# A change to a kernel

A Trainium2 kernel in Tile. Each change is traced through the code before it is run; then its result is given, and at the end why.

## The inputs

From the reference program:

~~~python
kernel_name = 'mk_conv_attn_hybrid_d4_conv_nchw128_5daa79'
~~~

The reference program's inputs, by name, type and shape:

~~~text
x: float32 [4, 128, 48, 48]
L0_conv_ln1_g: float32 [128]
L0_conv_ln1_b: float32 [128]
L0_conv_in_proj_w: float32 [512, 128]
L0_conv_conv_w: float32 [256, 1, 3, 3]
L0_conv_conv_b: float32 [256]
L0_conv_x_proj_w: float32 [4, 40, 256]
L0_conv_dt_w: float32 [4, 256, 8]
L0_conv_dt_b: float32 [4, 256]
L0_conv_A_logs: float32 [4, 256, 16]
L0_conv_Ds: float32 [4, 256]
L0_conv_outn_g: float32 [256]
L0_conv_outn_b: float32 [256]
L0_conv_out_proj_w: float32 [128, 256]
L1_conv_w_off: float32 [27, 128, 3, 3]
L1_conv_b_off: float32 [27]
L1_conv_weight: float32 [128, 128, 3, 3]
L1_conv_gamma: float32 [128]
L1_conv_beta: float32 [128]
L1_conv_run_mean: float32 [128]
L1_conv_run_var: float32 [128]
L2_attn_tok_W: float32 [128, 128]
L2_attn_tok_b: float32 [128]
L2_attn_ln1_g: float32 [8, 128]
L2_attn_ln1_b: float32 [8, 128]
L2_attn_Wq: float32 [8, 128, 128]
L2_attn_bq: float32 [8, 128]
L2_attn_Wk: float32 [8, 128, 128]
L2_attn_bk: float32 [8, 128]
L2_attn_Wv: float32 [8, 128, 128]
L2_attn_bv: float32 [8, 128]
L2_attn_Wo: float32 [8, 128, 128]
L2_attn_bo: float32 [8, 128]
L2_attn_ln2_g: float32 [8, 128]
L2_attn_ln2_b: float32 [8, 128]
L2_attn_W1: float32 [8, 128, 512]
L2_attn_b1: float32 [8, 512]
L2_attn_W2: float32 [8, 512, 128]
L2_attn_b2: float32 [8, 128]
L2_attn_proj: float32 [8, 44, 16]
L2_attn_enc_lin_W: float32 [128, 10]
L2_attn_enc_lin_b: float32 [10]
L2_attn_dec_lin_W: float32 [10, 128]
L2_attn_dec_lin_b: float32 [128]
L2_ffn_gate_w: float32 [64, 128]
L2_ffn_gate_b: float32 [64]
L2_ffn_weight1: float32 [64, 129, 512]
L2_ffn_weight2: float32 [64, 513, 128]
L3_attn_qkv_w: float32 [384, 128]
L3_attn_qkv_b: float32 [384]
L3_attn_out_w: float32 [128, 128]
L3_attn_out_b: float32 [128]
L3_ffn_gate_w: float32 [64, 128]
L3_ffn_gate_b: float32 [64]
L3_ffn_weight1: float32 [64, 129, 512]
L3_ffn_weight2: float32 [64, 513, 128]
~~~

## The kernel

This version passes the check below. Parts that the changes do not touch are left out, as marked.

~~~python
from contextlib import ExitStack
import numpy as np
import concourse.bass as bass
import concourse.tile as tile
from concourse import mybir
from concourse.masks import make_identity
F32 = mybir.dt.float32
I32 = mybir.dt.int32
AF = mybir.ActivationFunctionType
ALU = mybir.AluOpType
AX = mybir.AxisListType
PSUM = bass.MemoryType.PSUM
DRAM = bass.MemoryType.DRAM
P = 128
NB = 4
C = 128
HW = 48
L = HW * HW
NT = L // P
BLK = 384
NBLK = L // BLK
G3 = BLK // P
DI = 256
ND = DI // P
NS = 16
NR = 8
NK = 4
CH = 768
NCH = L // CH
TAPS = 9
TW = HW + 3
TROWS = TW * TW
NOFF = 3 * TAPS
NL = 8
NH2 = 8
DH2 = 16
NF = 44
DFF = 512
LAT = 10
FCH = -(-NH2 * NF // P)
VW = DH2 + 1
EPSF = 1e-4
NE = 64
HID = 512
NHC = HID // P
TOPK = 8
EG = 4
QC = P // EG
NH3 = 4
DH3 = C // NH3
NP3 = NH3 // 2
NEG = -1.0e30
ORDERED = set(
    getattr(mybir.EngineType, e) for e in ("PE", "Activation", "DVE", "Pool")
)
class Env:
    def __init__(self, ctx, tc):
        self.tc, self.nc = tc, tc.nc
        nc = self.nc
        self.const = ctx.enter_context(tc.tile_pool(name="const", bufs=1))
        self.ident = self.const.tile([P, P], F32, name="ident")
        make_identity(nc, self.ident)
        self.ones_row = self.const.tile([1, P], F32, name="ones_row")
        nc.vector.memset(self.ones_row, 1.0)
        self.half = self.const.tile([P, NB * NT], F32, name="half")
        nc.vector.memset(self.half, -0.5)
def layer0(env, dr, io, table, offs):
    with ExitStack() as ctx:
        _layer0(ctx, env, dr, io, table, offs)
PIECES = [
    (k, c if k < 2 else NCH - 1 - c, c) for k in (0, 2, 1, 3) for c in range(NCH)
# ... lines 72 to 77 stand in the diff
def _layer0(ctx, env, dr, io, table, offs):
    nc, tc, ident = env.nc, env.tc, env.ident
    cp = ctx.enter_context(tc.tile_pool(name="l0c", bufs=1))
    wp = ctx.enter_context(tc.tile_pool(name="l0w", bufs=1))
    sp = ctx.enter_context(tc.tile_pool(name="l0s", bufs=2))
    ps = ctx.enter_context(tc.tile_pool(name="l0p", bufs=2, space=PSUM))
    pf = ctx.enter_context(tc.tile_pool(name="l0f", bufs=1, space=PSUM))
    pu = ctx.enter_context(tc.tile_pool(name="l0u", bufs=1, space=PSUM))
    py = ctx.enter_context(tc.tile_pool(name="l0y", bufs=1, space=PSUM))
    def load(name, shape):
# ... lines 88 to 94 stand in the diff
    ipT = load("l0_ipT", [P, 2 * DI])
    cw = load("l0_cw", [P, ND, TAPS])
    cb = load("l0_cb", [P, ND])
    xpT = load("l0_xpT", [P, ND, NK, NR + 2 * NS])
    dtT = load("l0_dtT", [NR, NK, DI])
    dtb = load("l0_dtb", [P, ND, NK])
    A = load("l0_Al", [P, ND, NK, NS])
    Ds = load("l0_Ds", [P, ND, NK])
    og = load("l0_og", [P, ND])
    ob = load("l0_ob", [P, ND])
    opT = load("l0_opT", [P, ND, C])
    woT = load("l1_woT", [P, TAPS, NOFF])
    bo = load("l1_bo", [NOFF, 1])
    one = cp.tile([P, 1], F32, name="one")
    nc.vector.memset(one, 1.0)
    nc.scalar.activation(A, A, AF.Exp)
    nc.vector.tensor_scalar_mul(A, A, -1.0)
    dsum = cp.tile([P, ND], F32, name="dsum")
    nc.vector.reduce_sum(dsum, Ds, axis=AX.X)
    diag = cp.tile([P, ND, TAPS, P], F32, name="diag")
    for d in range(ND):
        for t in range(TAPS):
            nc.vector.tensor_scalar_mul(diag[:, d, t, :], ident, cw[:, d, t : t + 1])
    pads = [cp.tile([P, HW + 2, HW + 2], F32, name=f"pad{d}") for d in range(ND)]
    for pad in pads:
        nc.gpsimd.memset(pad, 0.0)
# ... lines 121 to 131 stand in the diff
    b0 = py.tile([P, CT], F32, name="b0")
    def rows_of(pad, j):
        return pad[:, 1 + 8 * j : 9 + 8 * j, 1 : 1 + HW]
    def taps(pp, weights, pad, r, lo, hi):
        for t in range(lo, hi):
            nc.tensor.matmul(
                pp,
                weights[:, t, :],
                pad[:, 4 * r + t // 3 : 4 * r + t // 3 + 4, t % 3 : t % 3 + HW],
                start=t == 0,
                stop=t == TAPS - 1,
            )
    def by_row(a):
        return a.rearrange("p (r w) -> p r w", w=HW)
    def standardise(x):
        mv = sp.tile([P, G3, nc.vector.BN_AGGR_DIM], F32, name="mv")
        s6 = sp.tile([P, G3, nc.vector.BN_STATS_DIM], F32, name="s6")
        rstd = sp.tile([P, G3], F32, name="rstd")
        def first():
            for g in range(G3):
                nc.vector.bn_stats(out=s6[:, g, :], in_=x[:, g, :])
                nc.vector.bn_aggr(out=mv[:, g, :], in_=s6[:, g, :])
            nc.vector.tensor_scalar_add(rstd, mv[:, :, 1], 1e-5)
            nc.gpsimd.tensor_tensor(rstd, rstd, env.half[:, :G3], ALU.pow)
        def second():
            for g in range(G3):
                nc.vector.scalar_tensor_tensor(
                    x[:, g, :],
                    x[:, g, :],
                    mv[:, g, 0:1],
                    rstd[:, g : g + 1].to_broadcast([P, x.shape[2]]),
                    op0=ALU.subtract,
                    op1=ALU.mult,
                )
        return first, second
    class Image:
        def __init__(self, b):
            self.b = b
            self.xn = dr.tile([P, L], F32, name="xn", bufs=2)
            self.y = dr.tile([P, ND, L], F32, name="yd", bufs=2)
            self.tok = dr.tile([L, C], F32, name="tok", bufs=2)
    def before(im, j):
        cols = bass.ts(j, BLK)
        t = {}
        def fetch():
            t["xb"] = sp.tile([P, BLK], F32, name="xb")
            nc.sync.dma_start(t["xb"], io["x"][im.b][:, cols])
        def turn():
            t["pt"] = pt = psum(P, G3, C)
            for g in range(G3):
                nc.tensor.transpose(pt[:, g, :], t["xb"][:, bass.ts(g, P)], ident)
        def turned():
            t["xt"] = sp.tile([P, G3, C], F32, name="xt")
            nc.scalar.copy(t["xt"], t.pop("pt"))
            t["first"], t["second"] = standardise(t["xt"])
        def back():
            t["pt"] = pt = psum(P, BLK)
            for g in range(G3):
                nc.tensor.transpose(pt[:, bass.ts(g, P)], t["xt"][:, g, :], ident)
        def normed():
            t["xn"] = sp.tile([P, BLK], F32, name="xn")
            nc.scalar.activation(t["xn"], t.pop("pt"), AF.Identity, bias=ln_b, scale=ln_g)
            nc.sync.dma_start(im.xn[:, cols], t["xn"])
        def project(d):
            t["pp"] = psum(P, BLK)
            nc.tensor.matmul(t["pp"], ipT[:, bass.ts(d, P)], t["xn"], start=True, stop=True)
        def padded(d):
            nc.vector.tensor_copy(rows_of(pads[d], j), by_row(t.pop("pp")))
        return [
            fetch,
            turn,
            turned,
            lambda: t["first"](),
            lambda: t["second"](),
            back,
            normed,
            lambda: project(0),
            lambda: (padded(0), project(1)),
            lambda: padded(1),
        ]
    def convolve(d, r):
        t = {}
        def third(i):
            if i == 0:
                t["pp"] = psum(P, HB)
            taps(t["pp"], diag[:, d], pads[d], r, 3 * i, 3 * i + 3)
        def out():
            nc.scalar.activation(
                u_hw[:, d, bass.ts(r, HB)], t.pop("pp"), AF.Identity, bias=cb[:, d : d + 1]
            )
        return [lambda: third(0), lambda: third(1), lambda: third(2), out]
    def activate():
        for d in range(ND):
            nc.scalar.activation(u_hw[:, d, :], u_hw[:, d, :], AF.Silu)
        nc.scalar.preload_act_table_set(EXP_LN)
    def columns(d, i):
        w = slice(i * (CH // HW), (i + 1) * (CH // HW))
        nc.gpsimd.tensor_copy(
            u_wh[:, d, bass.ts(i, CH)].rearrange("p (w h) -> p w h", h=HW),
# ... lines 231 to 241 stand in the diff
        for a in lists:
            if out:
                last, head = out.pop(), a[0]
                out.append(lambda last=last, head=head: (last(), head()))
                a = a[1:]
# ... lines 247 to 253 stand in the diff
            self.im, self.k, self.c, self.ci = im, k, c, ci
            self.at = c * CH
            self.ct = 0 if k < 2 else CH - CT
            self.cv = CT if k < 2 else 0
    def prepare(x, before_it):
        k, at = x.k, x.at
        t = {}
        def u(d, lo, n):
            return (u_wh if k % 2 else u_hw)[:, d, at + lo : at + lo + n]
        def project(s):
            if s == 0:
                t["xd"] = sp.tile([NR + 2 * NS, CH], F32, name="xd", bufs=1)
            t["pp"] = pu.tile([NR + 2 * NS, BLK], F32, name="pu", tag="pu")
            for d in range(ND):
                nc.tensor.matmul(
                    t["pp"],
                    xpT[:, d, k, :],
                    u(d, s * BLK, BLK),
                    start=d == 0,
                    stop=d == ND - 1,
                )
        def projected(s):
            nc.scalar.copy(t["xd"][:, bass.ts(s, BLK)], t.pop("pp"))
            if s == CH // BLK - 1:
                x.rows = dr.tile([NS, CH], F32, name="rows", bufs=2)
                nc.sync.dma_start(x.rows, t["xd"][NR : NR + NS, :])
        def tokens():
            n = NR + 2 * NS
            t["bc"] = pu.tile([P, TPC, n], F32, name="pu", tag="pu")
            for m in range(TPC):
                nc.tensor.transpose(t["bc"][:, m, :], t["xd"][:, bass.ts(m, P)], ident[:n, :n])
        def by_token():
            x.bc = sp.tile([P, TPC, 2 * NS], F32, name="bct")
            nc.vector.tensor_copy(x.bc, t.pop("bc")[:, :, NR:])
        def raw(s, d):
            t["pp"] = pu.tile([P, BLK], F32, name="pu", tag="pu")
            nc.tensor.matmul(
                t["pp"],
                dtT[:, k, bass.ts(d, P)],
                t["xd"][:NR, bass.ts(s, BLK)],
# ... lines 294 to 296 left out
        def parts(s, d):
            if s == 0 and d == 0:
                x.delta = sp.tile([P, ND, CH], F32, name="delta")
                t["e"] = sp.tile([P, ND, CH], F32, name="e", bufs=1)
            sub = bass.ts(s, BLK)
            bias = dtb[:, d, k : k + 1]
            pp = t.pop("pp")
# ... lines 304 to 307 left out
        def rounded(d):
            if d == 0:
                x.du = sp.tile([P, ND, CH], F32, name="du")
            nc.vector.scalar_tensor_tensor(
# ... lines 312 to 314 left out
                one.to_broadcast([P, CH]),
# ... lines 316 to 326 left out
        def inputs(d):
            nc.vector.tensor_mul(x.du[:, d, :], x.delta[:, d, :], u(d, 0, CH))
        def turn():
            t["pp"] = pu.tile([P, CT // P, P], F32, name="pu", tag="pu")
# ... lines 331 to 334 left out
        def turned():
            x.duT = sp.tile([P, CT // P, P], F32, name="duT")
            nc.scalar.copy(x.duT, t.pop("pp"))
        def carry():
            x.before = before_it if x.ci else None
            if x.ci < NCH - 1:
                x.carry = sp.tile([P, ND, NS], F32, name="carry")
# ... lines 342 to 381 left out
    def row(x, n):
        x.rB = x.__dict__.get("rB", {})
        x.rB[n] = sp.tile([P, CH], F32, name="rB", bufs=3)
        nc.sync.dma_start(x.rB[n], x.rows[n : n + 1, :].to_broadcast([P, CH]))
    def decay(x, n, d):
        dA = sp.tile([P, CH], F32, name=f"dA{d}")
        x.__dict__.setdefault("dA", {})[n, d] = dA
        nc.scalar.activation(dA, x.delta[:, d, :], AF.Exp, scale=A[:, d, x.k, n : n + 1])
    def times_b(x, n, engine):
        if engine is nc.gpsimd:
            h = sp.tile([P, ND, CH], F32, name="h", bufs=HBUF)
            x.__dict__.setdefault("h", {})[n] = h
            own = slice(x.ct, x.ct + CT)
            nc.gpsimd.tensor_mul(h[:, 1, own], x.du[:, 1, own], x.rB[n][:, own])
        elif engine is nc.vector:
            own = slice(x.cv, x.cv + CH - CT)
            b = x.rB.pop(n)[:, own].unsqueeze(1).to_broadcast([P, ND, CH - CT])
            nc.vector.tensor_mul(x.h[n][:, :, own], x.du[:, :, own], b)
        else:
# ... lines 401 to 408 left out
            del x.dB[n]
    def scan(x, n, d, part=None):
        h, da = x.h[n][:, d, :], x.dA[n, d]
        b, first = h, 0.0
        if x.before is not None:
            first = x.before.carry[:, d, n : n + 1]
        if part == 0:
            own = slice(x.ct, x.ct + CT)
            h, da, b = h[:, own], da[:, own], b0
        elif part == 1:
            own = slice(x.cv, x.cv + CH - CT)
            i = CT - 1 if x.k < 2 else CH - CT
            first = h[:, i : i + 1]
            h, da = h[:, own], da[:, own]
# ... lines 423 to 426 left out
        if part != 0:
            del x.dA[n, d]
    def keep(x, n):
        if x.ci < NCH - 1:
            end = CH - 1 if x.k < 2 else 0
            nc.gpsimd.tensor_copy(x.carry[:, :, n : n + 1], x.h[n][:, :, end : end + 1])
    def turn(x, n, q):
        tt = ps.tile([P, 2, DI], F32, name="ps", tag="ps")
# ... lines 435 to 439 left out
        for m in range(2):
            hs = sp.tile([P, DI], F32, name="hs", bufs=6)
            x.__dict__.setdefault("hs", {})[n, q, m] = hs
            nc.scalar.activation(
                hs, tt[:, m, :], AF.Copy, scale=x.bc[:, 2 * q + m, NS + n : NS + n + 1]
            )
    def back(x, n, q):
        for m in range(2):
            hs = x.hs.pop((n, q, m))
            for d in range(ND):
                nc.tensor.matmul(
                    yp[:, q, (2 * d + m) * P : (2 * d + m + 1) * P],
                    hs[:, bass.ts(d, P)],
                    ident,
                    is_transpose=True,
                    start=n == 0 and m == 0 and d == 0,
                    stop=n == NS - 1 and m == 1 and d == ND - 1,
                )
        if q == TPC // 2 - 1:
            del x.h[n]
    def take(x, q):
        if q == 0:
            x.ys = sp.tile([P, ND, CH], F32, name="ys", bufs=1)
        nc.scalar.copy(
            x.ys[:, :, q * 2 * P : (q + 1) * 2 * P],
            yp[:, q, :].rearrange("p (d f) -> p d f", d=ND),
        )
    def collect(x, d):
        src = x.ys[:, d, :]
        if x.k % 2:
            w0 = x.c * (CH // HW)
            dst = y[:, d, :].rearrange("p (h w) -> p w h", w=HW)
            dst = dst[:, w0 : w0 + CH // HW, :]
            src = src.rearrange("p (w h) -> p w h", h=HW)
        else:
            dst = y[:, d, x.at : x.at + CH]
        if x.k == 0:
            nc.vector.scalar_tensor_tensor(
                dst,
                u_hw[:, d, x.at : x.at + CH],
                dsum[:, d : d + 1],
                src,
                op0=ALU.mult,
                op1=ALU.add,
            )
        else:
            nc.vector.tensor_add(dst, dst, src)
        if (x.k, x.c, x.ci) == PIECES[-1] and d == ND - 1:
            nc.sync.dma_start(x.im.y, y)
    def after(im, j):
# ... lines 490 to 500 stand in the diff
            for g in range(g0, g1):
                for d in range(ND):
                    nc.tensor.transpose(
                        pt[:, g - g0, bass.ts(d, P)], t["yb"][:, d, bass.ts(g, P)], ident
                    )
        def turned(g0, g1):
            if g0 == 0:
                t["yt"] = sp.tile([P, G3, DI], F32, name="yt", bufs=1)
            nc.scalar.copy(t["yt"][:, g0:g1, :], t.pop("pt"))
            if g1 == G3:
                t["first"], t["second"] = standardise(t["yt"])
        def back_y(d):
            t["pt"] = pt = psum(P, BLK)
            for g in range(G3):
# ... lines 515 to 521 stand in the diff
                AF.Identity,
                bias=ob[:, d : d + 1],
                scale=og[:, d : d + 1],
            )
        def gate(d):
            t["pz"] = psum(P, BLK)
            nc.tensor.matmul(
                t["pz"],
                ipT[:, DI + d * P : DI + (d + 1) * P],
                t["xn"],
                start=True,
                stop=True,
# ... lines 534 to 540 stand in the diff
            nc.scalar.preload_act_table_set(EXP_LN)
        def gated():
            nc.vector.tensor_mul(t["yn"], t["yn"], t["z"])
        def project():
            t["po"] = psum(P, BLK)
            for d in range(ND):
                nc.tensor.matmul(
                    t["po"], opT[:, d, :], t["yn"][:, d, :], start=d == 0, stop=d == ND - 1
                )
        def added():
            nc.vector.tensor_add(t["xb"], t["xb"], t.pop("po"))
            nc.gpsimd.tensor_copy(rows_of(pads[0], j), by_row(t["xb"]))
        def to_table():
            t["pt"] = pt = psum(P, G3, P)
            for g in range(G3):
                nc.tensor.transpose(pt[:, g, :], t["xb"][:, bass.ts(g, P)], ident)
        def out():
            xt = sp.tile([P, G3, C], F32, name="xt")
            nc.scalar.copy(xt, t.pop("pt"))
            nc.sync.dma_start(im.tok[cols, :].rearrange("(g p) c -> p g c", p=P), xt)
            if j == NBLK - 1:
                tb = table[im.b * TROWS : (im.b + 1) * TROWS, :].rearrange(
                    "(y x) (q c) -> y x q c", x=TW, c=C
                )
                for q in range(4):
                    y0, x0 = 2 - q // 2, 2 - q % 2
                    nc.sync.dma_start(
                        tb[y0 : y0 + HW, x0 : x0 + HW, q, :],
                        im.tok.rearrange("(y x) c -> y x c", x=HW),
                    )
        return [
            fetch,
            lambda: turn_y(0, 2),
            lambda: (turned(0, 2), turn_y(2, 3)),
            lambda: turned(2, 3),
            lambda: t["first"](),
            lambda: t["second"](),
            lambda: back_y(0),
            lambda: (normed(0), back_y(1)),
            lambda: normed(1),
            lambda: gate(0),
            lambda: (gate_out(0), gate(1)),
            lambda: gate_out(1),
            silu,
            gated,
            project,
            added,
            to_table,
            out,
        ]
    def offsets(im, j):
        t = {}
        def third(i, n):
            if n == 0:
                t["pp"] = psum(NOFF, HB)
# ... lines 596 to 603 stand in the diff
        def turn():
            t["pt"] = pt = psum(P, G3, NOFF)
            for g in range(G3):
                nc.tensor.transpose(
                    pt[:, g, :], t["fo"][:, bass.ts(g, P)], ident[:NOFF, :NOFF]
                )
        def out():
            ft = sp.tile([P, G3, NOFF], F32, name="ft")
            nc.vector.tensor_copy(ft, t.pop("pt"))
            i0 = im.b * NT + j * G3
            nc.sync.dma_start(offs[:, i0 : i0 + G3, :], ft)
        return [
            lambda: third(0, 0),
            lambda: third(0, 1),
            lambda: third(0, 2),
            lambda: (rows(0), third(1, 0)),
            lambda: third(1, 1),
            lambda: third(1, 2),
            lambda: rows(1),
            turn,
# ... lines 624 to 629 stand in the diff
    images = [Image(b) for b in range(NB)]
    pieces = [Piece(images[b], *p) for b in range(NB) for p in PIECES]
    def step_of(g):
        return (pieces[g // NS], g % NS) if 0 <= g < len(pieces) * NS else None
    def do(part, g, *rest):
        if step_of(g):
            part(*step_of(g), *rest)
    class Lane:
        def __init__(self, items, places):
            self.items, self.places, self.at, self.done = items, places, 0, 0
        def go(self):
            self.at += 1
            while self.done * self.places < len(self.items) * min(self.at, self.places):
# ... lines 643 to 649 stand in the diff
        for g in range(2):
            do(spread, g)
        do(times_b, 0, nc.gpsimd)
        do(times_b, 0, nc.vector)
        do(times_b, 0, nc.tensor)
        for d in range(ND):
            do(decay, 0, d)
        lanes = {}
        def fill():
            for lane in lanes.values():
                lane.go()
        for g in range(len(pieces) * NS + 2):
            i, n = divmod(g, NS)
            b, p = divmod(i, NPI)
# ... lines 664 to 670 stand in the diff
                    items.insert(q * (gap + 1), c)
                lanes["image"] = Lane(items, 3 * (5 * NS - 5))
            if (p, n) == (5, 0) and b + 1 < NB:
                lanes["image"] = Lane(pre(images[b + 1]), 3 * 6 * NS)
            ended = pieces[i - 1] if n == 1 and 0 < i <= len(pieces) else None
            ending = pieces[i - 1] if n == 0 and i else None
            do(row, g + 3)
            do(scan, g, 0, 0)
            do(keep, g - 1)
            do(times_b, g + 1, nc.gpsimd)
            do(spread, g + 2)
            do(scan, g, 0, 1)
            do(decay, g + 1, 0)
            do(turn, g - 1, 0)
            do(turn, g - 1, 1)
            do(back, g - 2, 2)
            if ended:
                take(ended, 2)
            do(turn, g - 1, 2)
            do(back, g - 1, 0)
            if ending:
                take(ending, 0)
            fill()
            do(back, g - 1, 1)
            if ending:
                take(ending, 1)
            do(decay, g + 1, 1)
            do(times_b, g + 1, nc.tensor)
            fill()
            fill()
            if n in (3, 4) and 0 < i < len(pieces):
                collect(pieces[i - 1], n - 3)
            do(times_b, g + 1, nc.vector)
# ... lines 704 to 709 stand in the diff
    with ExitStack() as ctx:
        _layer1(ctx, env, io, table, offs, T)
def _layer1(ctx, env, io, table, offs, T):
    nc, tc, ident = env.nc, env.tc, env.ident
    cp = ctx.enter_context(tc.tile_pool(name="l1c", bufs=1))
    sp = ctx.enter_context(tc.tile_pool(name="l1s", bufs=2))
    ps = ctx.enter_context(tc.tile_pool(name="l1p", bufs=3, space=PSUM))
    po = ctx.enter_context(tc.tile_pool(name="l1o", bufs=2, space=PSUM))
    grid = cp.tile([P, 2, NT, TAPS], F32, name="grid")
    nc.sync.dma_start(grid, io["l1_grid"])
    w = cp.tile([P, TAPS, C], F32, name="w")
    nc.sync.dma_start(w, io["l1_w"])
    def row(name):
        t = cp.tile([P, C], F32, name=name)
        nc.scalar.dma_start(t, io[name].to_broadcast([P, C]))
        return t
    scale, shift, mean, var = (row("l1_" + n) for n in ("gamma", "beta", "mean", "var"))
    nc.vector.tensor_scalar_add(var, var, 1e-5)
    nc.scalar.sqrt(var, var)
    nc.vector.reciprocal(var, var)
    nc.vector.tensor_mul(scale, scale, var)
    nc.vector.tensor_mul(mean, mean, scale)
    nc.vector.tensor_sub(shift, shift, mean)
    for t in range(TAPS):
        nc.vector.tensor_mul(w[:, t, :], w[:, t, :], scale)
    for b in range(NB):
        o = sp.tile([P, NT, NOFF], F32, name="o")
        nc.sync.dma_start(o, offs[:, b * NT : (b + 1) * NT, :])
        pos = sp.tile([P, 2, NT, TAPS], F32, name="pos")
        for a in range(2):
            nc.vector.tensor_add(pos[:, a], o[:, :, a * TAPS : (a + 1) * TAPS], grid[:, a])
        nc.vector.tensor_scalar(pos, pos, -2.0, float(HW), op0=ALU.max, op1=ALU.min)
        ti = sp.tile([P, 2, NT, TAPS], I32, name="ti")
        nc.vector.tensor_copy(ti, pos)
        fl = sp.tile([P, 2, NT, TAPS], F32, name="fl")
        nc.vector.tensor_copy(fl, ti)
        gt = sp.tile([P, 2, NT, TAPS], F32, name="gt")
        nc.vector.tensor_tensor(gt, fl, pos, ALU.is_gt)
        nc.vector.tensor_sub(fl, fl, gt)
        far = sp.tile([P, 2, NT, TAPS], F32, name="far")
        nc.vector.tensor_sub(far, pos, fl)
# ... lines 751 to 768 left out
        for i in range(NT):
            sT = sp.tile([P, TAPS, P], F32, name="sT")
            for t0 in range(0, TAPS, 3):
                pt = ps.tile([P, 3, P], F32, name="pt")
# ... lines 773 to 797 left out
def moments(env, pool, src):
    nc = env.nc
    n = src.shape[1]
# ... lines 801 to 809 left out
def normed_T(env, sp, ps, src, mean, rstd, i0, out, scale=1.0, bias=None):
    nc = env.nc
    xn = sp.tile([P, G3, C], F32, name="xn", tag="xn")
    for g in range(G3):
        i = i0 + g
        nc.vector.tensor_scalar(
            xn[:, g, :],
# ... lines 817 to 822 left out
    pt = ps.tile([P, BLK], F32, name="pt", tag="ps")
    for g in range(G3):
        nc.tensor.transpose(pt[:, bass.ts(g, P)], xn[:, g, :], env.ident)
# ... lines 826 to 828 left out
        nc.scalar.activation(out, pt, AF.Identity, bias=bias, scale=scale)
# ... lines 830 to 832 left out
NBL = NB * NBLK
# ... lines 834 to 838 left out
def _layer2(ctx, env, io, T):
    nc, tc, ident, ones = env.nc, env.tc, env.ident, env.ones_row
    cp = ctx.enter_context(tc.tile_pool(name="l2c", bufs=1))
    wp = ctx.enter_context(tc.tile_pool(name="l2w", bufs=2))
    bp = ctx.enter_context(tc.tile_pool(name="l2b", bufs=3))
    sp = ctx.enter_context(tc.tile_pool(name="l2s", bufs=2))
    dr = ctx.enter_context(tc.tile_pool(name="l2d", bufs=1, space=DRAM))
    ps = ctx.enter_context(tc.tile_pool(name="l2p", bufs=7, space=PSUM))
    pcp = ctx.enter_context(tc.tile_pool(name="l2pc", bufs=1, space=PSUM))
    def load(name, shape):
        t = cp.tile(shape, F32, name=name, bufs=1)
        nc.sync.dma_start(t, io[name])
        return t
    def psum(*shape):
        return ps.tile(list(shape), F32, name="psum", tag="ps")
    cols = load("l2_cols", [P, NL, NCOL])
    cos = load("l2_cos", [P, L])
    sin = load("l2_sin", [P, L])
    sq_sum = load("l2_sqsum", [P, NH2])
    own = load("l2_own", [P, FCH, NH2, VW])
# ... lines 859 to 862 left out
    dec_b = cp.tile([P, 1, C], F32, name="dec_b")
    nc.sync.dma_start(dec_b[:, 0, :], io["l2_dec_b"].to_broadcast([P, C]))
    tok_w = load("l2_tok_w", [P, C])
    tok_b = cp.tile([P, 1, C], F32, name="tok_b")
    nc.sync.dma_start(tok_b[:, 0, :], io["l2_tok_b"].to_broadcast([P, C]))
    full = cp.tile([P, P], F32, name="full")
    nc.vector.memset(full, EPSF)
    ones8 = cp.tile([NH2, P], F32, name="ones8")
    nc.vector.memset(ones8, 1.0)
    e_bufs = [cp.tile([P, FCH * P], F32, name=f"e{n}") for n in range(G3)]
# ... lines 873 to 895 left out
    def normed(st, b, j, engine, name):
        mv, rstd = st
        xn = sp.tile([P, G3, C], F32, name=name, bufs=1)
        for g in range(G3):
            i = j * G3 + g
            engine.tensor_scalar(
                xn[:, g, :],
# ... lines 903 to 908 left out
        return xn
    def transposed(xn, pt):
        for g in range(G3):
            nc.tensor.transpose(pt[:, bass.ts(g, P)], xn[:, g, :], ident)
# ... lines 913 to 916 left out
    for b in range(NB):
        first = stats()
        for j in range(NBLK):
# ... lines 920 to 922 left out
        st1.append(stats())
        for j in range(NBLK):
# ... lines 925 to 934 left out
    def weights(i):
        def weight(name, shape):
            t = wp.tile(shape, F32, name=name)
# ... lines 938 to 946 left out
    def prepare(w):
        nc.gpsimd.tensor_scalar_mul(w["proj"], w["proj"], DH2**-0.25)
        w["wv17"] = wp.tile([P, NH2, VW], F32, name="wv17")
        nc.gpsimd.memset(w["wv17"], 0.0)
        nc.gpsimd.tensor_copy(
            w["wv17"][:, :, :DH2], w["wv"].rearrange("p (h d) -> p h d", d=DH2)
        )
        rows = w["rows"]
        pb = psum(1, C)
        nc.tensor.matmul(pb, w["col"](BV), w["wo"], start=True, stop=True)
        nc.vector.tensor_add(rows[:, 0, :], rows[:, 0, :], pb)
        pb = psum(P, 2, C)
        nc.tensor.matmul(pb, ones, rows.rearrange("p r c -> p (r c)"), start=True, stop=True)
        w["bias"] = wp.tile([P, 2, C], F32, name="bias")
        nc.scalar.copy(w["bias"], pb)
# ... lines 962 to 977 left out
    class Layer:
        def __init__(self, i, first):
# ... lines 980 to 983 left out
            self.after = [stats() for b in range(NB)]
            self.image = [{} for b in range(NB)]
            self.block = {}
    def block(y, n):
        b, j = divmod(n, NBLK)
        return y.block.setdefault(n, {}), y.image[b], b, j
    def k0(y, n):
        t, s, b, j = block(y, n)
        t["xn"] = normed(y.first[b], b, j, nc.gpsimd, "kn")
        biased(y.w, 0, b, j)
    def k1(y, n):
        t, s, b, j = block(y, n)
        col = y.w["col"]
        if j % (NBLK // 2) == 0:
            s.setdefault("dk", []).append(bp.tile([P, NT // 2, NH2 * NF], F32, name="dk"))
            s.setdefault("v", []).append(bp.tile([P, NT // 2, NH2, VW], F32, name="v"))
        if j == 0:
            s["kmax"] = sp.tile([P, NT, NH2], F32, name="kmax")
            s["xs"] = sp.tile([P, NBLK], F32, name="xs")
        pt = psum(P, BLK)
        transposed(t["xn"], pt)
# ... lines 1005 to 1017 left out
    def k3(y, n):
        t, s, b, j = block(y, n)
        t0 = j * G3 % (NT // 2)
        dk, v = s["dk"][2 * j // NBLK], s["v"][2 * j // NBLK]
# ... lines 1022 to 1044 left out
    def largest_keys(s):
# ... lines 1046 to 1049 left out
        def tokens():
# ... lines 1051 to 1053 left out
            s["xb"] = sp.tile([P, P], F32, name="xb")
            nc.vector.tensor_scalar_mul(s["xb"], full, xs)
# ... lines 1056 to 1075 left out
    def context(y, s, c):
        n = chunk(c).stop - chunk(c).start
        out = s["pc"][:n, c, :]
        nc.tensor.matmul(
            out, s["xb"][:, :n], y.w["wv17"].rearrange("p h d -> p (h d)"), start=True, stop=False
# ... lines 1081 to 1090 left out
        nc.vector.tensor_mul(s["kv"][:n, c, :], out, own[:n, c].rearrange("p h d -> p (h d)"))
    def q0(y, n):
        t, s, b, j = block(y, n)
        col = y.w["col"]
        t["q"], t["qsq"] = rotated(y.w, "wq", col(BQ), col(BQS), t.pop("xT"), j)
# ... lines 1096 to 1113 left out
    def q2(y, n):
        t, s, b, j = block(y, n)
        t["eT"] = []
        for g in range(G3):
# ... lines 1118 to 1122 left out
            t["eT"].append(eT)
# ... lines 1124 to 1153 left out
        pp = psum(P, G3, C)
# ... lines 1155 to 1170 left out
        pt = psum(P, BLK)
# ... lines 1172 to 1181 left out
    def f3(y, n):
        t, s, b, j = block(y, n)
        pp = psum(P, G3, C)
# ... lines 1185 to 1194 left out
        if not y.latent:
            measure(y.after[b], b, j)
    def f4(y, n):
        t, s, b, j = block(y, n)
        if not y.latent:
            finish(y.after[b], j * G3, (j + 1) * G3)
# ... lines 1201 to 1204 left out
        pt = psum(P, BLK)
# ... lines 1206 to 1216 left out
    def m2(y, n):
# ... lines 1218 to 1220 left out
        pp = psum(P, G3, C)
# ... lines 1222 to 1224 left out
        measure(y.after[b], b, j)
    def m3(y, n):
# ... lines 1227 to 1229 left out
        finish(y.after[b], j * G3, (j + 1) * G3)
    layers = {0: Layer(0, st1)}
    prepare(layers[0].w)
# ... lines 1233 to 1236 left out
    pieces = []
    def whole(y, n):
        if n % NBLK == NBLK - 1:
            s = y.image[n // NBLK]
            pieces.extend(largest_keys(s))
            pieces.extend(lambda hd=hd: key_exp(s, hd) for hd in range(NH2))
            pieces.extend(lambda c=c: context(y, s, c) for c in range(FCH))
    def some(count):
        for _ in range(count):
            if pieces:
                pieces.pop(0)()
    with tc.manual_schedule(engines=ORDERED):
        for slot in range(-1, NL * NBL + FLAG + 3):
            i, n = divmod(slot, NBL)
            if i + 1 < NL and n == FLAG + 4:
                layers[i + 1] = Layer(i + 1, layers[i].after)
            if i + 1 < NL and n == NBL - 3:
                prepare(layers[i + 1].w)
# ... lines 1255 to 1280 left out
    for b in range(NB):
        for j in range(NBLK):
# ... lines 1283 to 1287 left out
def experts(env, io, pre, T, out=None):
    with ExitStack() as ctx:
        _experts(ctx, env, io, pre, T, out)
def _experts(ctx, env, io, pre, T, final):
    nc, tc, ident = env.nc, env.tc, env.ident
    cp = ctx.enter_context(tc.tile_pool(name=pre + "c", bufs=1))
    wp = ctx.enter_context(tc.tile_pool(name=pre + "w", bufs=4))
    sp = ctx.enter_context(tc.tile_pool(name=pre + "s", bufs=2))
    ps = ctx.enter_context(tc.tile_pool(name=pre + "p", bufs=8, space=PSUM))
    w1_io, w2_io = io[pre + "w1"], io[pre + "w2"]
    npair = NB // 2
    def psum(*shape):
        return ps.tile(list(shape), F32, name="psum", tag="ps")
    gate_w = cp.tile([P, NE], F32, name="gate_w")
    nc.sync.dma_start(gate_w, io[pre + "gate_w"])
    gate_b = cp.tile([P, 1], F32, name="gate_b")
    for r in range(2):
        nc.sync.dma_start(gate_b[r * NE : (r + 1) * NE, :], io[pre + "gate_b"])
    b1 = cp.tile([NE, HID], F32, name="b1")
    nc.scalar.dma_start(b1, w1_io[:, C, :])
    b2 = cp.tile([NE, C], F32, name="b2")
    nc.scalar.dma_start(b2, w2_io[:, HID, :])
    xh = cp.tile([P, NB * NT, C], F32, name="xh")
    G = cp.tile([P, npair, L], F32, name="G")
    for b in range(NB):
# ... lines 1313 to 1317 left out
        for j in range(NBLK):
# ... lines 1319 to 1336 left out
    pooled = cp.tile([P, NE, QC], F32, name="pooled")
    nc.gpsimd.memset(pooled, 0.0)
    for q in range(npair):
# ... lines 1340 to 1349 left out
        rest = sp.tile([P, L], F32, name="rest", bufs=1)
# ... lines 1351 to 1353 left out
        for j in range(NBLK):
# ... lines 1355 to 1370 left out
    oT = cp.tile([P, NB, NE], F32, name="oT")
    for e0 in range(0, NE, EG):
# ... lines 1373 to 1387 left out
        for g in range(EG):
            own = ident[:NE, e0 + g : e0 + g + 1].to_broadcast([NE, QC])
            nc.tensor.matmul(ph[g * QC : (g + 1) * QC, :], own, b1, start=False, stop=True)
        h = sp.tile([P, P, NHC], F32, name="h")
        nc.scalar.activation(h.rearrange("p f c -> p (f c)"), ph, AF.Gelu)
        pt = psum(P, NHC, P)
# ... lines 1394 to 1407 left out
        for g in range(EG):
            own = ident[:NE, e0 + g : e0 + g + 1].to_broadcast([NE, QC])
            nc.tensor.matmul(po[g * QC : (g + 1) * QC, :], own, b2, start=False, stop=True)
        o4 = sp.tile([P, C], F32, name="o4")
        nc.scalar.copy(o4, po)
        pt = psum(P, EG, QC)
# ... lines 1414 to 1417 left out
    for q in range(npair):
        pt = psum(P, C)
# ... lines 1420 to 1422 left out
        for r in range(2):
            half = slice(r * NE, (r + 1) * NE)
            b = 2 * q + r
            for j in range(NBLK):
# ... lines 1427 to 1462 left out
def _layer3(ctx, env, io, T):
    nc, tc, ident = env.nc, env.tc, env.ident
    cp = ctx.enter_context(tc.tile_pool(name="l3c", bufs=1))
    bp = ctx.enter_context(tc.tile_pool(name="l3b", bufs=2))
    sp = ctx.enter_context(tc.tile_pool(name="l3s", bufs=2))
    ps = ctx.enter_context(tc.tile_pool(name="l3p", bufs=1, space=PSUM))
# ... lines 1469 to 1471 left out
    def load(name, shape):
        t = cp.tile(shape, F32, name=name)
        nc.sync.dma_start(t, io[name])
        return t
    def psum(*shape):
        return ps.tile(list(shape), F32, name="ps", tag="ps")
# ... lines 1478 to 1484 left out
    spread = [cp.tile([P, G3, P], F32, name=f"spread{i}") for i in range(NP3)]
    values = [cp.tile([P, NT, NH3, 2 * DH3], F32, name=f"v{i}") for i in range(2)]
# ... lines 1487 to 1491 left out
    def normed(im):
        t = {}
        def some(g0):
            if g0 == 0:
# ... lines 1496 to 1498 left out
                im.q = bp.tile([P, NP3, L], F32, name="q")
                im.k = bp.tile([P, NP3, L], F32, name="k")
# ... lines 1501 to 1507 left out
    def prepare(im, j):
        at = bass.ts(j, BLK)
        t = {}
        def norm():
            t["xn"] = sp.tile([P, G3, C], F32, name="xn")
            for g in range(G3):
                i = j * G3 + g
                nc.vector.tensor_scalar(
                    t["xn"][:, g, :],
# ... lines 1517 to 1522 left out
        def turn():
            pt = psum(P, BLK)
            for g in range(G3):
                nc.tensor.transpose(pt[:, bass.ts(g, P)], t["xn"][:, g, :], ident)
# ... lines 1527 to 1557 left out
    def largest(im, j, p):
        neg = spread[p]
        t = {}
        def part(i, s):
# ... lines 1562 to 1575 left out
            if end == n:
                own = sc[:, :, n - P - at : n - at]
                nc.vector.tensor_add(own, own, later.unsqueeze(1).to_broadcast([P, 2, P]))
# ... lines 1579 to 1608 left out
    def scores(x, t):
# ... lines 1610 to 1623 left out
        if t >= x.j * G3:
            own = pT[:, :, g0 * P : (g0 + 1) * P]
            nc.gpsimd.affine_select(
                out=own,
                in_=own,
# ... lines 1629 to 1635 left out
    def weighed(x, t):
# ... lines 1637 to 1640 left out
        pT = x.pT.pop(t)
# ... lines 1642 to 1680 left out
    images = [Image(b) for b in range(NB)]
    blocks = [Block(im, j, p) for im in images for j in range(NBLK) for p in range(NP3)]
    def preparation(im):
        return normed(im) + [s for j in range(NBLK) for s in prepare(im, j)]
# ... lines 1685 to 1687 left out
    with tc.manual_schedule(engines=ORDERED):
# ... lines 1689 to 1691 left out
        run(normed(images[0]) + prepare(images[0], 0))
        parts, take = largest(images[0], 0, 0)
        run(parts + [take])
        others = [s for j in range(1, NBLK) for s in prepare(images[0], j)]
        waiting, done, doing = [], [], []
        for i, x in enumerate(blocks):
            n = x.last + 1
            if x.j == 0 and x.p == 0 and x.im.b + 1 < NB:
                others += preparation(images[x.im.b + 1])
            following = blocks[i + 1] if i + 1 < len(blocks) else None
            parts, take = largest(following.im, following.j, following.p) if following else ([], None)
            if following and following.im is x.im and x.im.b == 0:
                need = (NBLK - 1 - following.j) * (2 + 2 * NP3 + 1)
                need += 0 if x.im.b + 1 == NB else len(preparation(images[1]))
                while len(others) > need:
                    others.pop(0)()
            total = len(parts)
            for t in range(n):
                scores(x, t)
                while parts and (total - len(parts)) * max(n - 1, 1) < total * (t + 1):
                    parts.pop(0)()
                if doing:
                    doing.pop(0)()
                if others and (t % 2 == 0 or n < 7):
                    others.pop(0)()
                waiting.append((x, t))
                if len(waiting) > UNIT_LAG:
                    y, s = waiting.pop(0)
# ... lines 1720 to 1733 left out
def program(tc, io, out):
    with ExitStack() as ctx:
        env = Env(ctx, tc)
        nc = tc.nc
        with ExitStack() as conv:
            dr = conv.enter_context(tc.tile_pool(name="dr", bufs=1, space=DRAM))
            table = dr.tile([NB * TROWS, 4 * C], F32, name="table")
            offs = dr.tile([P, NB * NT, NOFF], F32, name="offs")
# ... lines 1742 to 1749 left out
def positions(dim):
# ... lines 1751 to 1753 left out
    s = np.arange(L, dtype=np.float32)[:, None] * inv[None, :].astype(np.float32)
    return np.sin(s), np.cos(s)
def constants():
    n, c = np.arange(L), np.arange(C)
# ... lines 1758 to 1763 left out
    own = np.zeros((FCH * P, NH2, VW), np.float32)
    for h in range(NH2):
        own[h * NF : (h + 1) * NF, h] = 1.0
    eps = np.zeros((NH2, VW), np.float32)
    eps[:, DH2] = L * EPSF
    return {
# ... lines 1770 to 1776 left out
        "l2_own": own.reshape(FCH, P, NH2, VW).transpose(1, 0, 2, 3),
# ... lines 1778 to 1780 left out
def layout(i):
    def chunks(a):
        a = a.reshape(a.shape[:-1] + (ND, P))
        return a.transpose((a.ndim - 1, a.ndim - 2) + tuple(range(a.ndim - 2)))
    def swapped(a):
        return a.reshape(a.shape[:-1] + (C // 2, 2))[..., ::-1].reshape(a.shape)
    l0 = {k[8:]: v for k, v in i.items() if k.startswith("L0_conv_")}
    l1 = {k[8:]: v for k, v in i.items() if k.startswith("L1_conv_")}
    l2 = {k[8:]: v for k, v in i.items() if k.startswith("L2_attn_")}
    l3 = {k[8:]: v for k, v in i.items() if k.startswith("L3_attn_")}
    perm = [*range(0, 2 * TAPS, 2), *range(1, 2 * TAPS, 2), *range(2 * TAPS, NOFF)]
# ... lines 1792 to 1804 left out
    o = {
        "x": i["x"].reshape(NB, C, L),
# ... lines 1807 to 1814 left out
        "l0_Al": l0["A_logs"].reshape(NK, ND, P, NS).transpose(2, 1, 0, 3),
# ... lines 1816 to 1819 left out
        "l1_woT": l1["w_off"].reshape(NOFF, C, TAPS)[perm].transpose(1, 2, 0),
# ... lines 1821 to 1848 left out
    for pre, name in (("f2_", "L2_ffn_"), ("f3_", "L3_ffn_")):
        o[pre + "gate_w"] = i[name + "gate_w"].T
        o[pre + "gate_b"] = i[name + "gate_b"][:, None]
        o[pre + "w1"] = i[name + "weight1"]
        o[pre + "w2"] = i[name + "weight2"]
    return o
def kernel(**inputs):
    from concourse import bacc
    from concourse.bass_utils import run_bass_kernel_spmd
    arrays = {**layout({k: np.asarray(v) for k, v in inputs.items()}), **constants()}
    arrays = {k: np.ascontiguousarray(v) for k, v in arrays.items()}
    nc = bacc.Bacc("TRN2", target_bir_lowering=False, num_devices=1)
    io = {
        k: nc.dram_tensor(k, v.shape, mybir.dt.from_np(v.dtype), kind="ExternalInput").ap()
        for k, v in arrays.items()
    }
    out = nc.dram_tensor("out", (NB, C, L), F32, kind="ExternalOutput").ap()
# ... lines 1866 to 1869 left out
~~~

## The check

Each version is built for the chip and then run in the instruction-level simulator with its race detector on. The run must end, and the outputs must be finite and agree with the reference within bounds. A version can fail by a data race, a semaphore race, a deadlock, NaN or inf, wrong values, a read of memory that it has not written, or a refusal by the build. The simulator fills memory that was never written with NaN and refuses most reads of bytes that still belong to an earlier tile. Tile gives a tile its slot at its first write; tiles of one tag take their slots in the order in which the code first writes them, while other ready work may be reordered; a deadlock over slots is found when the kernel is built. The race detector takes semaphore waits and drains, with what follows from them, as order. Queue order serves between TensorE's matmuls and transposes, except in the row-tile case below; on another engine it does not order a compute instruction's write after an earlier compute instruction's read, whatever the distance. It also counts as data races, when nothing orders them, two engines on one PSUM bank and 32-partition quadrant, reads included; two matmuls from different row tiles of one tiling mode into one bank and quadrant; and two Pool instructions in which different Q7 cores both read or both write the same 16 partitions, the cores being counted from each operand's start partition. A wait on an engine's compute instruction covers its earlier compute instructions. Most reads of SBUF or PSUM bytes last written under another tensor's name are refused, padding included.

## Change 1, to the kernel above

~~~diff
--- before.py
+++ after.py
@@ -72,6 +72,7 @@
 ]
 NPI = len(PIECES)
 TPC = CH // P
+ZW = 256
 CT = 512
 HBUF = 3
 HB = BLK // 2
@@ -88,7 +89,12 @@
         t = cp.tile(shape, F32, name=name)
         nc.sync.dma_start(t, io[name])
         return t
+    banks = []
     def psum(*shape):
+        if banks:
+            banks.append(banks.pop(0))
+            pool, name = banks[-1]
+            return pool.tile(list(shape), F32, name=name, tag=name)
         return pf.tile(list(shape), F32, name="pf", tag="pf")
     ln_g = load("l0_ln_g", [P, 1])
     ln_b = load("l0_ln_b", [P, 1])
@@ -121,11 +127,11 @@
     u_hw = wp.tile([P, ND, L], F32, name="u_hw")
     u_wh = wp.tile([P, ND, L], F32, name="u_wh")
     y = wp.tile([P, ND, L], F32, name="y")
-    zero = y.rearrange("p d f -> p (d f)")
+    zero = cp.tile([P, ZW], F32, name="zero")
     nc.gpsimd.memset(zero, 0.0)
     flat = table.rearrange("r c -> (r c)").rearrange("(p f) -> p f", p=P)
-    for i in range(0, flat.shape[1], ND * L):
-        w = min(ND * L, flat.shape[1] - i)
+    def clear(i):
+        w = min(ZW, flat.shape[1] - i)
         nc.sync.dma_start(flat[:, i : i + w], zero[:, :w])
     pair = ND * 2 * P
     yp = py.tile([P, TPC // 2, pair], F32, name="yp")
@@ -231,11 +237,12 @@
             u_hw[:, d, :].rearrange("p (h w) -> p w h", w=HW)[:, w, :],
         )
     def merged(lists, lag):
+        starts = lag if isinstance(lag, list) else [i * lag for i in range(len(lists))]
         out = []
-        for t in range(max(i * lag + len(a) for i, a in enumerate(lists))):
-            for i, a in enumerate(lists):
-                if 0 <= t - i * lag < len(a):
-                    out.append(a[t - i * lag])
+        for t in range(max(i + len(a) for i, a in zip(starts, lists))):
+            for i, a in zip(starts, lists):
+                if 0 <= t - i < len(a):
+                    out.append(a[t - i])
         return out
     def chained(lists):
         out = []
@@ -247,7 +254,7 @@
             out += a
         return out
     def pre(im):
-        items = merged([before(im, j) for j in range(NBLK)], 10)
+        items = merged([before(im, j) for j in range(NBLK)], 3 if banks else 10)
         return items + chained([convolve(d, r) for r in range(L // HB) for d in range(ND)]) + [activate]
     class Piece:
         def __init__(self, im, k, c, ci):
@@ -490,11 +497,16 @@
         cols = bass.ts(j, BLK)
         t = {}
         def fetch():
-            t["yb"] = sp.tile([P, ND, BLK], F32, name="yb", bufs=1)
+            if banks:
+                t["yb"] = sp.tile([P, ND, CH], F32, name="h", bufs=HBUF)[:, :, :BLK]
+                t["xn"] = sp.tile([P, CH], F32, name="dA0")[:, :BLK]
+                t["xb"] = sp.tile([P, CH], F32, name="rB", bufs=3)[:, :BLK]
+            else:
+                t["yb"] = sp.tile([P, ND, BLK], F32, name="yb", bufs=1)
+                t["xn"] = sp.tile([P, BLK], F32, name="xn")
+                t["xb"] = sp.tile([P, BLK], F32, name="xb")
             nc.sync.dma_start(t["yb"], im.y[:, :, cols])
-            t["xn"] = sp.tile([P, BLK], F32, name="xn")
             nc.sync.dma_start(t["xn"], im.xn[:, cols])
-            t["xb"] = sp.tile([P, BLK], F32, name="xb")
             nc.sync.dma_start(t["xb"], io["x"][im.b][:, cols])
         def turn_y(g0, g1):
             t["pt"] = pt = psum(P, g1 - g0, DI)
@@ -515,7 +527,11 @@
                 nc.tensor.transpose(pt[:, bass.ts(g, P)], t["yt"][:, g, bass.ts(d, P)], ident)
         def normed(d):
             if d == 0:
-                t["yn"] = sp.tile([P, ND, BLK], F32, name="yn", bufs=1)
+                if banks:
+                    t["yn"] = sp.tile([P, CH], F32, name="dA1")
+                    t["yn"] = t["yn"].rearrange("p (d f) -> p d f", d=ND)
+                else:
+                    t["yn"] = sp.tile([P, ND, BLK], F32, name="yn", bufs=1)
             nc.scalar.activation(
                 t["yn"][:, d, :],
                 t.pop("pt"),
@@ -534,7 +550,7 @@
             )
         def gate_out(d):
             if d == 0:
-                t["z"] = sp.tile([P, ND, BLK], F32, name="yt", bufs=1)
+                t["z"] = sp.tile([P, ND, BLK], F32, name="yb" if banks else "yt", bufs=1)
             nc.scalar.copy(t["z"][:, d, :], t.pop("pz"))
         def silu():
             nc.scalar.activation(t["z"], t["z"], AF.Silu)
@@ -596,8 +612,12 @@
             taps(t["pp"], woT, pads[0], 2 * j + i, 3 * n, 3 * n + 3)
         def rows(i):
             if i == 0:
-                t["fo"] = sp.tile([P, G3, DI], F32, name="yt", bufs=1)
-                t["fo"] = t["fo"].rearrange("p g c -> p (g c)")[:NOFF, :BLK]
+                if banks:
+                    t["fo"] = sp.tile([NR + 2 * NS, CH], F32, name="xd", bufs=1)
+                else:
+                    t["fo"] = sp.tile([P, G3, DI], F32, name="yt", bufs=1)
+                    t["fo"] = t["fo"].rearrange("p g c -> p (g c)")
+                t["fo"] = t["fo"][:NOFF, :BLK]
             nc.scalar.activation(
                 t["fo"][:, bass.ts(i, HB)], t.pop("pp"), AF.Identity, bias=bo
             )
@@ -624,6 +644,12 @@
             out,
         ]
     def post(im):
+        if banks:
+            lists = [f(im, j) for f in (after, offsets) for j in range(NBLK)]
+            starts = [6 * j for j in range(NBLK)]
+            starts += [6 * min(j + 1, NBLK - 1) + 17 for j in range(NBLK)]
+            starts[-1] += 6
+            return merged(lists, starts)
         return merged([after(im, j) for j in range(NBLK)], 18) + chained(
             [offsets(im, j) for j in range(NBLK)]
         )
@@ -643,7 +669,12 @@
                 self.items[self.done]()
                 self.done += 1
     with tc.manual_schedule(engines=ORDERED):
-        for s in pre(images[0]) + prepare(pieces[0], None):
+        free = [(pf, "pf"), (ps, "ps"), (pu, "pu"), (ps, "ps")]
+        banks += free
+        for s in pre(images[0]):
+            s()
+        del banks[:]
+        for s in prepare(pieces[0], None):
             s()
         for g in range(3):
             do(row, g)
@@ -664,7 +695,10 @@
             if n == 0 and i + 1 < len(pieces):
                 lanes["next"] = Lane(prepare(pieces[i + 1], pieces[i]), 3 * (NS - 3))
             if (p, n) == (0, 5) and b < NB:
-                items = post(images[b - 1]) if b else []
+                if b:
+                    items = post(images[b - 1])
+                else:
+                    items = [lambda i=i: clear(i) for i in range(0, flat.shape[1], ZW)]
                 cols = [lambda d=d, j=j: columns(d, j) for j in range(NCH) for d in range(ND)]
                 gap = len(items) // len(cols)
                 for q, c in enumerate(cols):
@@ -704,6 +738,7 @@
             do(scan, g, 1)
         for d in range(ND):
             collect(pieces[-1], d)
+        banks += free
         for s in post(images[-1]):
             s()
 def layer1(env, io, table, offs, T):
~~~

### Trace

**Step 1. The diff, hunk by hunk.**
- `ZW = 256` is added.
- `psum()` gets a list `banks`. When it is non-empty, the list is rotated and the tile comes from tag "pf", "ps" or "pu".
- `zero` becomes its own [P, 256] tile in `cp` and `y` is no longer memset. The clearing loop becomes `clear(i)`, 256 columns per DMA.
- `merged` accepts a list of start times. `pre` uses lag 3 when `banks` is set.
- `after.fetch` with banks takes `h` (3 slots), `dA0` (2) and `rB` (3). `yn` takes `dA1` and `z` takes `yb`.
- `offsets.rows` with banks takes tag `xd`, [40, 768], cut to [27, 384].
- `post` with banks merges 12 lists with explicit starts.
- The driver turns banks on for the first `pre` and the last `post`, puts the clears in image 0's lane, and leaves other images on the old path.

**Step 2. PSUM space.** `ps` has 2 banks, `pf` 1, `pu` 1, `yp` 3 (3 x 512 fp32) and `b0` 1. That makes 8. The rotation adds no tag and each requested shape is at most 2 KiB: [P, 2, DI] is 512 fp32. The space is unchanged.

**Step 3. Is `y` read before it is written, now that the memset is gone?** `collect` for `x.k == 0` writes `dst` with `scalar_tensor_tensor` from `u_hw` and `src`, without reading `dst`. PIECES starts with k = 0, c = 0, 1, 2, which covers 3 x 768 = 2304 columns for both d. Later k values add. Every byte of `y` has a writer first.

**Step 4. Is the whole table cleared?** The table has 4 x 2601 x 512 = 5,326,848 elements, 41,616 per partition. `range(0, 41616, 256)` gives 163 pieces, the last of width 144. With the 6 `columns` items the lane holds 169. It has 225 places and gets 15 x 5 = 75 steps of three `fill()` calls, so it is drained at (5, 0), before `u_wh` is needed and before image 0's `post`. Overlapping table writes go through the same DRAM tile, whose accesses Tile tracks. This closes.

**Step 5. SBUF.** `zero` adds 1 KiB. The lines holding the `dB` tile are left out, so the total cannot be formed.

**Step 6. First `pre`, lag 3.** PSUM is allocated at items 1, 5, 7, 8 and freed at 2, 6, 8, 9. Per 3-step period the order is A7, A1, free 7, A8, A5, free 1, free 8, free 5. There are four allocations per period and four slots, so a tag comes round after 4 allocations, and the longest-lived tile (item 1's) is freed after 2 more. `xt` lives from item 2 to item 5 and has 2 slots. No cycle here.

**Step 7. SBUF tags in the last `post`.** `after(j)` starts at 6j. `xb` on `rB` lives over items 0 to 16, and the fourth user arrives at 18. `xn` on `dA0` lives 0 to 10, third user at 12. `yn` on `dA1` lives 7 to 14, third user at 19. `yt` lives 2 to 7, next at 8. `z` on `yb` lives 10 to 13, next at 16. `fo` on `xd` lives 3 to 7, next at 9. All fit. For the data, `added` of block j+1 comes at 6(j+1)+15 and `offsets(j)` starts at 6(j+1)+17, so the halo row is there.

**Step 8. PSUM tags in the last `post`: can a one-slot tag be asked for while its tile still needs later TensorE work?** `banks += free` starts afresh, so allocation k uses `free[k % 4]`: 0 is pf, 1 ps, 2 pu, 3 ps. `after` allocates at items 1, 2, 6, 7, 9, 10, 14, 16; `offsets` allocates at items 0, 3, 7. Starts for `after` are 0, 6, 12, 18, 24, 30; for `offsets` 23, 29, 35, 41, 47, 53.

Up to t = 22, blocks 0 and 1 have made 8 each, block 2 has made 6 and block 3 has made 2: allocations 0 to 23. Then:
- t23: offsets 0 item 0 is 24 (pf).
- t24: block 3 item 6 is 25.
- t25: block 3 item 7 is 26, block 4 item 1 is 27.
- t26: block 2 item 14 is 28 (pf), block 4 item 2 is 29, offsets 0 item 3 is 30 (pu).
- t27: block 3 item 9 is 31.
- t28: block 2 item 16 is 32 (pf), block 3 item 10 is 33.
- t29: offsets 1 item 0 is 34 (pu).
- t30: block 4 item 6 is 35 (ps), offsets 0 item 7 is 36 (pf).
- t31: block 4 item 7 is 37 (ps), block 5 item 1 is 38 (pu).

**Step 9. The two close meetings.** Allocation 28 wants pf while 24 is live. All three `third(0, n)` of offsets 0 were issued by t25. The reader `rows(0)` is a ScalarE instruction at t26, behind `normed(1)` and `turned(0, 2)`, whose inputs TensorE has already made. ScalarE can proceed while TensorE waits, so this one resolves.

Allocation 38 wants pu while 34 is live. Tile 34 is offsets 1's `t["pp"]`, written by items 0, 1, 2 at t29, t30, t31 and read by `rows(0)` at t32. In `merged`, the `after` lists precede the `offsets` lists within one t, because `lists = [f(im, j) for f in (after, offsets) ...]`. So at t31 TensorE's order is block 5's `turn_y(0, 2)`, then offsets 1's `third(0, 2)`.

`turn_y` needs the single pu slot. The slot is freed by `rows(0)`, which needs `third(0, 2)`, which stands behind `turn_y` on TensorE. `tc.manual_schedule(engines=ORDERED)` includes "PE", so the order written is the order kept. `pu` has `bufs=1`, leaving no second slot. The cycle is closed.

**Step 10. Could the count be off by one?** The item lists are printed in full apart from bodies, and each `psum` call is visible in `turn_y`, `back_y`, `gate`, `project`, `to_table`, `third` with n = 0, and `turn`. Both tiles lie four allocations apart (34, 36 mod 4 differ; 34 and 38 agree). A uniform shift could put the pair on "ps", where the slot of offsets 0's `turn` could be freed by VectorE, but 34 % 4 = 2 selects pu.

**Step 11. Weighing.** Clearing, the missing memset, the SBUF reuse and the first `pre` hold up. The final `post` has a slot cycle on tag "pu" at t = 31, fixed by program order rather than by timing. The forecast is that slot allocation finds a deadlock while building. The remaining doubt is whether the ordered mode lets `third(0, 2)` pass the blocked transpose.

Verdict before the run: it deadlocks (chance of passing: 12 in 100).

### Result

The version deadlocked.

~~~text
DeadlockException: Deadlock detected!
Tile pu_51740 (needed by I-51741, InstMatmult from kernel.py::515) is waiting for a slot of tag 'pu' (without tag= or offset=, a tile's tag is its name) of pool 'l0u' (bufs=1); all of that tag's slots are held by pu_51710.
If the tiles on a line above must be live at the same time, raise bufs= for their tag or give some of them another tag.
  line 1901, in kernel: with tile.TileContext(nc) as tc:
~~~

## Trying a fix

Step 9 found this fault. The message's pu_51740, with I-51741 at kernel.py::515, fits its allocation 38, block 5's turn_y(0, 2); pu_51710, holding the only slot of tag 'pu', fits allocation 34, offsets 1's accumulator, kept open over three items.

~~~diff
--- before.py
+++ after.py
@@ -608,7 +608,10 @@
         t = {}
         def third(i, n):
-            if n == 0:
+            if banks and n < 2:
+                return
+            lo = 0 if banks else 3 * n
+            if lo == 0:
                 t["pp"] = psum(NOFF, HB)
-            taps(t["pp"], woT, pads[0], 2 * j + i, 3 * n, 3 * n + 3)
+            taps(t["pp"], woT, pads[0], 2 * j + i, lo, 3 * n + 3)
         def rows(i):
             if i == 0:
~~~

With banks, all nine taps run at n == 2, so offsets allocates at items 2, 5 and 7 and each tile is read one item later. A full six-step period allocates A6, O7, A7, A1, O2, A14, A2, A9, A16, A10, O5. For each one, the tile four allocations earlier already has its reader issued, and ramps only widen that distance. Starts and halo order stay. The remaining risk is a later fault in the reused SBUF tags or a race that the build hid. Chance of passing: 84 in 100.

The patched version passed the check.

The run confirms that the slot deadlock is gone and that no later fault in the reused SBUF tags shows in the check; the patched version was not run on a chip. The patch cures the fault. It gives up the spreading of each offsets accumulation over three items in the last `post`: nine taps now go out at once, interleaved less finely with `after`. Chaining the offsets lists behind all `after` lists would be another place, at the cost of their overlap.

## Why change 1 failed

The deciding rule comes from the code and the message: under `manual_schedule(engines=ORDERED)` TensorE keeps program order, and a one-slot tag cannot be granted while its tile needs later work there. Before the change, `post` kept one psum tile open at a time: `after` lists of 18 items were merged with a lag of 18, and the `offsets` lists were chained behind them.

On a chip. The build stops while the instructions are being ordered, so no program exists and nothing reaches a chip.

The trace in hindsight. The forecast was right. Step 9 decided it, resting on the count in step 8, which a recount confirms. The earlier meeting on `pf`, 28 against 24, does resolve, since the three `third(0, n)` of offsets 0 end at t = 25.

The result settles the doubt left in step 11: `third(0, 2)` does not pass the blocked transpose. Step 5 left the SBUF total open because of left-out lines; the patched version keeps the `zero` tile and builds.

To carry over. When software-pipelined item lists share a rotation of PSUM tags under an ordered schedule, number the allocations and check, for each tag, that at the first write of a new tile one of the tag's slots is free or can be freed without TensorE work that stands behind that write. That work includes the matmuls into the old tile and whatever its readers wait for, also through earlier instructions of their own queues. With one slot, every matmul into the old tile must therefore be issued before the first write of the next. Do this above all where a tile is filled over several time steps while other lists go first within a step.
